# A change to a kernel

A Trainium2 kernel in raw Bass. Each change is traced through the code before it is run; then its result is given, and at the end why.

## The inputs

From the reference program:

~~~python
kernel_name = 'mk_adaln_d1_jaxref_r8_39fba8'
_drawn_inputs = setup_inputs
def setup_inputs(seed: int=0):
    np.random.seed(seed)
    _w = jnp.asarray
    def _L0_attn_setup():
        import jax, jax.numpy as jnp
        import numpy as np
        N_HEADS = 16
        def _alibi_causal_mask(T, n_heads, dtype):
            slopes = (1.0 / jnp.power(2.0, jnp.arange(1, n_heads + 1, dtype=dtype)))[:, None, None]
            idx = jnp.arange(T)
            rel = (idx[None, :] - idx[:, None]).astype(dtype)
            alibi = jnp.tril(rel)
            causal = jnp.where(idx[None, :] > idx[:, None], -jnp.inf, 0.0).astype(dtype)
            return (alibi + causal)[None, :, :] * slopes
        key = jax.random.key(seed)
        ks = jax.random.split(key, 5)
        B, T, C = (2, 256, 128)
        scale = 0.02
        return {'x': jax.random.normal(ks[0], (B, T, C), dtype=jnp.float32), 'W_attn': jax.random.normal(ks[1], (C, 3 * C), dtype=jnp.float32) * scale, 'b_attn': jax.random.normal(ks[2], (3 * C,), dtype=jnp.float32) * scale, 'W_proj': jax.random.normal(ks[3], (C, C), dtype=jnp.float32) * scale, 'b_proj': jax.random.normal(ks[4], (C,), dtype=jnp.float32) * scale}
    _L0_attn_in = _L0_attn_setup()
    def _L0_ffn_setup():
        import jax, jax.numpy as jnp
        import numpy as np
        B, S, D, F_DIM, E, TOPK = (2, 128, 128, 512, 8, 2)
        key = jax.random.key(seed)
        k0, k1, k2, k3 = jax.random.split(key, 4)
        hidden_states = jax.random.normal(k0, (B, S, D), dtype=jnp.float32)
        router_w = jax.random.normal(k1, (E, D), dtype=jnp.float32) * 0.02
        w1 = jax.random.normal(k2, (E, F_DIM, D), dtype=jnp.float32) * 0.02
        w2 = jax.random.normal(k3, (E, D, F_DIM), dtype=jnp.float32) * 0.02
        expert_scale = jnp.ones((E,), dtype=jnp.float32)
        return {'hidden_states': hidden_states, 'router_w': router_w, 'w1': w1, 'w2': w2, 'expert_scale': expert_scale}
    _L0_ffn_in = _L0_ffn_setup()
    _L0_c = _w((lambda *s: np.random.randn(*s).astype(np.float32) * 0.05)(1, 128))
    _L0_wmod = _w((lambda *s: np.random.randn(*s).astype(np.float32) * 0.05)(128, 6 * 128) * 128 ** (-0.5))
    _d = {'L0_attn_x': _L0_attn_in['x'], 'L0_attn_W_attn': _L0_attn_in['W_attn'], 'L0_attn_b_attn': _L0_attn_in['b_attn'], 'L0_attn_W_proj': _L0_attn_in['W_proj'], 'L0_attn_b_proj': _L0_attn_in['b_proj'], 'L0_ffn_router_w': _L0_ffn_in['router_w'], 'L0_ffn_w1': _L0_ffn_in['w1'], 'L0_ffn_w2': _L0_ffn_in['w2'], 'L0_ffn_expert_scale': _L0_ffn_in['expert_scale'], 'L0_c': _L0_c, 'L0_wmod': _L0_wmod}
    _x0 = _d['L0_attn_x']
    _d['L0_attn_x'] = jax.random.normal(jax.random.fold_in(jax.random.key(seed), 1), (1, 2048, 128), dtype=_x0.dtype)
    del _x0
    return _d
def setup_inputs(seed=0):
    import zlib
    import numpy as np
    out = dict(_drawn_inputs(seed))
    spreads = {'L0_ffn_expert_scale': (1.0, 0.6)}
    factors = {'L0_attn_W_attn': 8.0,
     'L0_attn_b_attn': 8.0,
     'L0_attn_W_proj': 8.0,
     'L0_attn_b_proj': 8.0,
     'L0_ffn_router_w': 7.208,
     'L0_ffn_w1': 6.346,
     'L0_ffn_w2': 6.311,
     'L0_c': 5.332,
     'L0_wmod': 5.65}
    for name, (base, spread) in spreads.items():
        noise = np.random.default_rng([zlib.crc32(name.encode()), seed]).standard_normal(out[name].shape)
        drawn = base * np.exp(spread * noise) if base else spread * noise
        out[name] = jnp.asarray(drawn.astype(out[name].dtype))
    for name, factor in factors.items():
        out[name] = (out[name] * factor).astype(out[name].dtype)
    return out
~~~

## The kernel

This version passes the check below. Parts that the changes do not touch are left out, as marked.

~~~python
from contextlib import ExitStack
import numpy as np
import concourse.bass as bass
from concourse import mybir
T, C, H, D = 2048, 128, 16, 8
P = 128
NT = T // P
CW = 512
NC_ = T // CW
TPC = CW // P
HG = 4
G = H // HG
E, F, TOPK = 8, 512, 2
# ... lines 14 to 63 stand in the diff
    return rows_
PLAN = {first: plan(first) for first in (True, False)}
def turns(p, first, last):
# ... lines 67 to 82 left out
PROJECT = {19: 0, 21: 1, 27: 2}
# ... lines 84 to 91 left out
def take(e, s, n):
    e.wait_ge(s, n)
    e.sem_inc(s, -n)
class Own:
# ... lines 96 to 101 left out
    def wait(self, n=None):
        self.e.wait_ge(self.s, self.n if n is None else n)
# ... lines 104 to 107 left out
def build(nc, a):
    fp32, bf16, fp32r = mybir.dt.float32, mybir.dt.bfloat16, mybir.dt.float32r
    ALU, ACT, AX = mybir.AluOpType, mybir.ActivationFunctionType, mybir.AxisListType
    ds = bass.ds
    with ExitStack() as ctx:
        def sb(name, shape, dt=fp32):
            return ctx.enter_context(nc.sbuf_tensor(name, shape, dt))
        def under(name, shape, dt=fp32):
            with nc.sbuf_tensor(name, shape, dt) as t:
                return t
        def sem(name):
# ... lines 119 to 125 stand in the diff
        wproj = sb("wproj_sb", [P, G, C])
        ccol = sb("ccol", [P, 1])
        probs = under("probs", [P, 2, HG, CW])
        hs_lo = sb("hs_lo", [P, 2, FC, CW], fp32r)
        early = probs[:, :, :, :].rearrange("p k h t -> p (k h t)")
# ... lines 131 to 149 left out
        h_hi = sb("h_hi", [P, T], fp32r)
        w1_hi = sb("w1_hi", [P, E * F], fp32r)
        q32 = sb("q32", [P, 2, CW])
        res = sb("res", [P, 2, CW])
# ... lines 154 to 174 stand in the diff
        yB = res[:, :, :].rearrange("p k (b q) -> p k b q", q=32)
        late = pieces[:, :, :, :, :].rearrange("p a b c t -> p (a b c t)").bitcast(fp32)
# ... lines 177 to 185 left out
        rank = sb("rank", [P, NT, E])
        hot = sb("hot", [P, 2, NT, E])
# ... lines 188 to 209 stand in the diff
        silu_c, silbc_s, mod_ps, gate_s = sem("silu_c"), sem("silbc_s"), sem("mod_ps"), sem("gate_s")
        var_s, rstd_s, xn_s, xT_ps, hT_s = sem("var_s"), sem("rstd_s"), sem("xn_s"), sem("xT_ps"), sem("hT_s")
        qk_ps, v_ps, q32_s, v_s, piece_s = sem("qk_ps"), sem("v_ps"), sem("q32_s"), sem("v_s"), sem("piece_s")
        piece_out = [sem(f"piece_out{c}") for c in range(NC_)]
        aug0_in = [sem(f"aug0_in{c}") for c in range(NC_)]
        aug_in, aug_free, const_in = sem("aug_in"), sem("aug_free"), [sem("const_in0"), sem("const_in1")]
        s1_ready, s1_free = sem("s1_ready"), sem("s1_free")
        nmax_s, nmp_s = sem("nmax_s"), sem("nmp_s")
        s2_ready, exp_done = sem("s2_ready"), sem("exp_done")
# ... lines 219 to 224 stand in the diff
        w2_dve, lo_s, back_s, acc_s = sem("w2_dve"), sem("lo_s"), sem("back_s"), sem("acc_s")
        ct_ps, ct_s, ct_out, cb_used, comb_s = sem("ct_ps"), sem("ct_s"), sem("ct_out"), sem("cb_used"), sem("comb_s")
        cb_in = [sem(f"cb_in{e}") for e in range(E)]
        hhi_s = sem("hhi_s")
        w1_s, hlo_s = sem("w1_s"), sem("hlo_s")
        lg_ps, lg_s, pe_s, d_s, ed_s = sem("lg_ps"), sem("lg_s"), sem("pe_s"), sem("d_s"), sem("ed_s")
        up_ready, hs_ready, y_ready, y_free = (sem(n) for n in ("up_ready", "hs_ready", "y_ready", "y_free"))
# ... lines 232 to 309 stand in the diff
                sp.dma_start(comb_dram[n, :, :].rearrange("n e p -> (n e) p"), combT[:, :]).then_inc(ct_out, 16)
                sp.wait_ge(ct_out, 16 * (k + 1))
            def load_weights(c, first):
                for e in range(E):
                    if not first:
                        take(sp, cb_used, 1)
                    src = comb_dram[ds(c * TPC, TPC), e, :].unsqueeze(0).to_broadcast([P, TPC, P])
                    sp.dma_start(combB[e].rearrange("p (n t) -> p n t", n=TPC), src).then_inc(cb_in[e], 16)
            def store_output(c):
                take(sp, out_s, 1)
                sp.dma_start(o_v[:, ds(c * TPC, TPC), :], x_sb[:, ds(c * TPC, TPC), :]).then_inc(stored, 16)
# ... lines 321 to 331 left out
        def _(pe):
            mm = nc.tensor.matmul
# ... lines 334 to 349 left out
            for c in range(NC_):
# ... lines 351 to 363 left out
                if c == 0:
                    pe.wait_ge(silbc_s, 1)
                    pe.wait_ge(modc_s, 1)
                    for n, m in enumerate((2, 5)):
# ... lines 368 to 374 stand in the diff
            def project(c, i):
                if i == 0:
                    pe.wait_ge(yn_s, NC_ * (G - 1) + c + 1)
                    pe.wait_ge(wp_s, 1)
                    if 0 < c < NC_ - 1:
                        pe.wait_ge(x2_s, c)
                t = (TPC * c + i) * P
                for g in range(G):
                    last = mm(banks(c)[0][:, i * C:(i + 1) * C], yn[:, g * T + t:g * T + t + P], wproj[:, g, :], start=(g == 0), stop=(g == G - 1))
                if i == TPC - 1:
                    last.then_inc(pj_ps, 1)
# ... lines 386 to 390 left out
            def logits(c):
# ... lines 392 to 395 left out
                for i in range(TPC):
                    t = (TPC * c + i) * P
                    last = mm(banks(c)[2][:, i * E:(i + 1) * E], hT[:, t:t + P], rwT[:, :], start=True, stop=True)
                last.then_inc(lg_ps, 1)
            def turn_weights(k):
                pe.wait_ge(comb_s, k + 1)
# ... lines 402 to 447 stand in the diff
                        pe.wait_ge(*freed[k])
                def value_products(p):
                    j, kbs = STEPS[p - 1]
                    pe.wait_ge(exp_done, HG * p)
                    if kbs[0] == 0:
                        take(pe, yT_pe, 1)
                    if kbs[0] == TPC * j:
                        take(pe, v_ready, 1)
                    at_ = 0
                    for kb in kbs:
                        w = width(j, kb)
                        for hh in range(HG):
                            ins = mm(pv[32 * hh:32 * hh + 32, CW - w:CW], v_cur[:, kb, hh, :], probs[:, (p - 1) % 2, hh, at_:at_ + w],
                                     start=(kb == 0), stop=(p == START[j + 1]), skip_group_check=True)
                            if hh == 0 and (p - 1 == 0 or (p - 1 - START[3] in (4, 8, 12))):
# ... lines 463 to 468 stand in the diff
                            pass1(TSTART[u + 1] + SETTLE)
# ... lines 470 to 498 stand in the diff
                        for way, do in ((TURN, turn_late), (LOGITS, logits)):
                            if p in way:
                                do(way[p])
                        if p == WEIGHTS_AT:
# ... lines 503 to 523 stand in the diff
            pe.wait_ge(lraw_s, NC_ - 1)
            pe.sem_inc(lo_s, RING1)
            pe.sem_inc(y_free, 2)
# ... lines 527 to 531 left out
            def chunk(t0, number):
                def down(e):
                    pe.wait_ge(lo_s, RING1 + FC * (e + 1))
# ... lines 535 to 571 left out
        def _(dve):
            own = Own(dve, dve_s)
# ... lines 574 to 584 left out
            def scale_tokens(c):
                dve.wait_ge(rstd_s, NC_ + c + 1)
# ... lines 587 to 593 left out
            dve.wait_ge(mod_ps, 1)
            own.inc(nc.vector.tensor_scalar(modc[:, 1:4:2], b1[:, 3, 1:4:2], 1.0, None, ALU.add))
# ... lines 596 to 602 stand in the diff
                dve.wait_ge(v_ps, c + 1)
                nc.vector.tensor_tensor(v_all[:, TPC * c:TPC * (c + 1), :], b1[:, 2, :].rearrange("p (b c) -> p b c", b=TPC),
                                        bv_bc[:, None, :].to_broadcast([P, TPC, C]), ALU.add).then_inc(v_s, 1)
            def gates():
# ... lines 607 to 610 left out
                own.wait()
                own.inc(nc.vector.tensor_tensor(gabs[:, :, :], g_ps, gabs[:, :, :], ALU.max))
                own.wait()
                own.inc(nc.vector.tensor_scalar(gabs[:, :, :], gabs[:, :, :], 0.25, None, ALU.max))
                own.wait()
                nc.vector.scalar_tensor_tensor(gate[:, :, :], gsgn[:, :, :], -1.0, gabs[:, :, :], ALU.add, ALU.mult).then_inc(gate_s, 1)
            for c in range(NC_):
# ... lines 618 to 626 stand in the diff
                    nc.vector.tensor_tensor(pieces[:, c % 2, n, 2, :], res[:, n, :], pieces[:, c % 2, n, 1, :], ALU.subtract).then_inc(piece_s, 1)
                if c < NC_ - 1:
                    biased_values(c)
# ... lines 630 to 636 stand in the diff
                mine.inc(nc.vector.transpose(yB[:, k, :, :].rearrange("p b q -> p (b q)"), yT[:, k, :]))
                mine.wait()
                nc.vector.reciprocal(rl[:, k, :], yB[:, k, :, D]).then_inc(rl_s, 1)
# ... lines 640 to 644 left out
            def group(first, last):
                n_task, at = 0, 0 if first else LEAD
                for p in range(-1, NSTEP):
# ... lines 648 to 654 left out
                    if last:
# ... lines 656 to 658 left out
                                do(way[p])
                        if p == WEIGHTS_AT:
# ... lines 661 to 677 stand in the diff
                            mine.wait()
                            nc.vector.tensor_reduce(nmax[:, j % 2, :, :].rearrange("p r h -> p (r h)"), part[:, j % 2, :, 0:j + 1], AX.X, ALU.max,
                                                    negate=True).then_inc(nmax_s, 1)
                dve.sem_inc(s1_ready, -n_task)
                mine.reset()
            V = nc.vector
            def step(ins):
                own.inc(ins)
                own.wait()
# ... lines 687 to 702 left out
            def route(k, part):
# ... lines 704 to 730 left out
                if part == 3:
# ... lines 732 to 735 left out
                    for b in range(TOPK):
                        step(V.tensor_tensor(hot[:, b, n, :], hot[:, b, n, :], wtop[:, b, n].unsqueeze(2).to_broadcast(wide), ALU.mult))
                    step(V.tensor_tensor(comb[:, n, :], hot[:, 0, n, :], hot[:, 1, n, :], ALU.add))
                    V.tensor_tensor(comb[:, n, :], comb[:, n, :], scale_bc[:, None, :].to_broadcast(wide), ALU.mult).then_inc(comb_s, 1)
# ... lines 740 to 749 stand in the diff
                own.inc(V.tensor_copy(w2_hi[:, n, :], w2T[:, n, :]))
                own.wait()
                V.tensor_tensor(w2_lo[:, n, :], w2T[:, n, :], w2_hi[:, n, :].bitcast(fp32), ALU.subtract).then_inc(w2_dve, 1)
# ... lines 753 to 764 left out
            def chunk(t_last, number):
                def add(e):
# ... lines 767 to 811 left out
        def _(act):
# ... lines 813 to 816 left out
            own = Own(act, act_s)
# ... lines 818 to 859 left out
            def group(first, last):
                n2 = 0
                def turned(u, n2):
                    act.wait_ge(s2_ready, n2)
                    copy = nc.scalar.activation(rows[:, u % 2, :], b2[0:3 * HG, (n2 - 1) % RING2, 0:CW // 2].bitcast(bf16), ACT.Copy)
                    if first and u == 0:
                        own.inc(copy)
                        own.wait()
                        send_rows(act, 0, 0)
                    else:
                        copy.then_inc(rows_s, 1)
                for u in turns(-1, first, last):
                    n2 += 1
                    turned(u, n2)
                for p in range(NSTEP + 1):
                    if p < NSTEP:
                        w = PASS2[p] // HG
                        if p >= 2:
                            act.wait_ge(pv_done, p - 1)
                        for hh in range(HG):
                            n2 += 1
                            act.wait_ge(s2_ready, n2)
                            nc.scalar.activation(probs[:, p % 2, hh, 0:w], b2[:, (n2 - 1) % RING2, 0:w], ACT.Exp).then_inc(exp_done, 1)
                        for u in turns(p, first, last):
                            n2 += 1
                            turned(u, n2)
                    if last and p in TURN:
                        features(TURN[p], 1)
                    if last and p in ROUTE_EXP:
                        route_exp(0, ROUTE_EXP[p])
                    if p in START[1:]:
                        j = START.index(p) - 1
                        act.wait_ge(pv_done, p)
                        nc.scalar.activation(yT[:, j % 2, :], pv[:, :], ACT.Copy).then_inc(yT_dve, 1)
                        nc.scalar.activation(tick[:, 8 + j:9 + j], ident[:, 0:1], ACT.Copy).then_inc(yT_pe, 1)
# ... lines 895 to 902 stand in the diff
                    e, f = divmod(n, FC)
                    if number == 0 and f == 0 and LAST_WAY.get(e) == "turn":
# ... lines 905 to 911 left out
                act.sem_inc(up_ready, -E * FC)
            chunk(0)
            chunk(1)
            with act.Fori(2, NC_):
                chunk(None)
# ... lines 917 to 930 stand in the diff
                pool.wait_ge(var_s, norms[0])
                n = slice(TPC * c, TPC * (c + 1))
                own.inc(nc.gpsimd.tensor_scalar(rstd[:, n], mv[:, n, 1], EPS, None, ALU.add))
                own.wait()
                if setup:
                    own.inc(nc.gpsimd.tensor_tensor(rstd[:, n], rstd[:, n], neg_half[:, 0:TPC], ALU.pow))
                    own.wait()
                    own.inc(nc.gpsimd.tensor_tensor(nmr[:, n], rstd[:, n], mv[:, n, 0], ALU.mult))
                    own.wait()
                    nc.gpsimd.tensor_scalar(nmr[:, n], nmr[:, n], -1.0, None, ALU.mult).then_inc(rstd_s, 1)
                else:
                    nc.gpsimd.tensor_tensor(rstd[:, n], rstd[:, n], neg_half[:, 0:TPC], ALU.pow).then_inc(rstd_s, 1)
# ... lines 943 to 960 stand in the diff
                b = slice(TPC * q, TPC * (q + 1))
                src = v_all[:, b, ds(g * HG * D, HG * D)].rearrange("p b (h d) -> p b h d", d=D)
                nc.gpsimd.tensor_copy(v_cur[:, b, :, 0:D], src).then_inc(v_ready, 1)
# ... lines 964 to 985 left out
            def group(g, first, last):
                for p in range(-1, NSTEP + 1):
                    for u in turns(p, first, last):
                        cut_maxima(u)
                    if p == 1:
                        take(pool, v_used, 1)
                        values(3, g)
                    if last and p in PROJECT:
                        deviation(PROJECT[p])
                    for base, j in NORM_AT:
                        if not (first and j == 3):
                            if p == base + 1:
                                spread(j)
                            if p == base + 3:
                                normal(j, g - 1 if j == 3 else g)
                    for q in range(3):
                        if p == START[3] + TPC * (q + 1) + 1:
                            take(pool, v_used, 1)
                            if not last:
                                values(q, g + 1)
                    if last and p in HIGH:
                        c = HIGH[p]
                        pool.wait_ge(hT_s, NC_ + c + 1)
                        t = slice(CW * c, CW * (c + 1))
                        nc.gpsimd.tensor_copy(h_hi[:, t], hT[:, t]).then_inc(hhi_s, 1)
                    if last and p in W1_AT:
                        e = W1_AT.index(p)
                        if e == 0:
                            pool.wait_ge(late_in, 5 * 16)
                        w = slice(e * F, (e + 1) * F)
                        own.inc(nc.gpsimd.tensor_copy(w1_hi[:, w], w1T[:, w]))
                        own.wait()
# ... lines 1018 to 1025 stand in the diff
            for e in range(2, E):
                n = slice(e * FC, (e + 1) * FC)
                own.inc(nc.gpsimd.tensor_copy(w2_hi[:, n, :], w2T[:, n, :]))
                own.wait()
                nc.gpsimd.tensor_tensor(w2_lo[:, n, :], w2T[:, n, :], w2_hi[:, n, :].bitcast(fp32), ALU.subtract).then_inc(w2_pool, 1)
                if e == 3:
                    deviation(NC_ - 1)
def kernel(L0_attn_x, L0_attn_W_attn, L0_attn_b_attn, L0_attn_W_proj, L0_attn_b_proj, L0_ffn_router_w, L0_ffn_w1, L0_ffn_w2,
# ... lines 1034 to 1039 left out
    wproj = np.zeros((HG, 32, G, C), f32)
    wproj[:, 0:D] = np.asarray(L0_attn_W_proj).reshape(G, HG, D, C).transpose(1, 2, 0, 3)
    wproj[0, D, 0] = np.asarray(L0_attn_b_proj)
    slope = (2.0 ** -np.arange(1, H + 1)).astype(f32)[:, None]
    t = np.arange(T)
    one = np.ones((H, T), f32)
    alibi = np.stack([np.stack([-P * slope * (t // P), one, -slope * (t % P), one]),
                      np.stack([one, P * slope * (t // P), one, slope * (t % P)])]).astype(ml_dtypes.bfloat16)
    q, k = np.arange(P)[:, None], np.arange(P)[None, :]
    mask = np.zeros((P, CW), f32)
# ... lines 1050 to 1076 left out
~~~

## The check

Each version is built for the chip and then run in the instruction-level simulator with its race detector on. The run must end, and the outputs must be finite and agree with the reference within bounds. A version can fail by a data race, a semaphore race, a deadlock, NaN or inf, wrong values, a read of memory that it has not written, or a refusal by the build. The simulator fills memory that was never written with NaN and refuses most reads of bytes that still belong to an earlier tile.

## Change 1, to the kernel above

~~~diff
--- before.py
+++ after.py
@@ -14,50 +14,50 @@
 FC = F // P
 EPS = 1e-5
 BIG = -1e30
-PAIR = 3 * D
-ALIBI0 = 3 * PAIR
-MAX0 = 93
+PAIRS = HG // 2
+HALF = P // 2
+PRODUCTS = 6
+ALIBI0 = PRODUCTS * D
+MAX0 = ALIBI0 + 4
 ROWS1, ROWS2 = MAX0, MAX0 + 3
-PAD0 = 64
 STEPS = [(j, kbs) for j in range(NC_) for kbs in [[kb] for kb in range(TPC * j)] + [[TPC * j], [TPC * j + 1, TPC * j + 3], [TPC * j + 2]]]
 NSTEP = len(STEPS)
 START = [[s[0] for s in STEPS].index(j) for j in range(NC_)] + [NSTEP]
-TASKS = [(j, c, r, hh) for j in range(NC_) for c in range(j + 1) for r in range(TPC) for hh in range(HG)]
-TSTART = [TPC * HG * j * (j + 1) // 2 for j in range(NC_ + 1)]
+TASKS = [(j, c, r, b) for j in range(NC_) for c in range(j + 1) for r in range(TPC) for b in range(PAIRS)]
+TSTART = [TPC * PAIRS * j * (j + 1) // 2 for j in range(NC_ + 1)]
 NTASK = len(TASKS)
-LEAD = 88
-FIRST_LEAD = 14
-SETTLE = 7
-VALUES_AFTER = {True: 2, False: 3}
-SECTION = 4
+LEAD = 44
+FIRST_LEAD = 7
+SETTLE = 4
 RING1, RING2 = 4, 3
+SLOTS = 2
 def width(j, sb):
     return CW - P * max(0, sb - TPC * j)
-OVER = 60
+OVER = 80
 PASS2 = [HG * sum(width(j, kb) for kb in kbs) for j, kbs in STEPS]
 PASS2_END = [sum(PASS2[:p]) for p in range(NSTEP + 1)]
 def task_width(k):
     j, c, r, _ = TASKS[k % NTASK]
     return (r + 1) * P if c == j else CW
 def vector_work(k):
-    return sum(task_width(i) + OVER for i in range(k))
+    return sum(2 * task_width(i) + OVER for i in range(k))
 def plan(first):
     if first:
-        knots = [(PASS2_END[START[j]], vector_work(TSTART[j + 1] + SETTLE + (12 if j else FIRST_LEAD))) for j in range(NC_)]
+        knots = [(PASS2_END[START[j]], vector_work(TSTART[j + 1] + SETTLE + (6 if j else FIRST_LEAD))) for j in range(NC_)]
         knots.append((PASS2_END[NSTEP], vector_work(NTASK + LEAD)))
     else:
         knots = [(0, vector_work(LEAD)), (PASS2_END[NSTEP], vector_work(NTASK + LEAD))]
     k, rows_ = 0 if first else LEAD, []
     for p in range(NSTEP):
         row = []
-        for hh in range(HG):
-            x = PASS2_END[p] + hh * PASS2[p] // HG
+        for b in range(PAIRS):
+            x = PASS2_END[p] + b * PASS2[p] // PAIRS
             for (x0, y0), (x1, y1) in zip(knots, knots[1:]):
                 if x0 <= x <= x1:
                     want = y0 + (y1 - y0) * (x - x0) / (x1 - x0)
             while k < NTASK + LEAD and vector_work(k + 1) <= want:
                 k += 1
-            if p == NSTEP - 1 and hh == HG - 1:
+            if p == NSTEP - 1 and b == PAIRS - 1:
                 k = NTASK + LEAD
             row.append(k)
         rows_.append(row)
@@ -119,7 +119,8 @@
             return ctx.enter_context(nc.semaphore(name))
         x_sb = sb("x_sb", [P, NT, C])
         ident = sb("ident_sb", [P, P])
-        mask = sb("mask_sb", [P, CW])
+        acc = sb("acc", [P, CW])
+        tmp = sb("tmp", [P, CW])[:, :]
         wqkv = sb("wqkv", [P, 3 * C])
         bqk = sb("bqk", [P, 2])
         bv_bc = sb("bv_bc", [P, C])
@@ -154,21 +155,23 @@
         pieces = sb("pieces", [P, 2, 2, 3, CW], bf16)
         v_all = xn
         v_cur = sb("v_cur", [P, NT, HG, 32])
-        q_aug = under("q_aug", [P, 2 * HG * T], bf16)
         w1T = under("w1T_sb", [P, E * F])
         w1_lo = sb("w1_lo", [P, E * F], fp32r)
-        w2_hi = sb("w2_hi", [P, E * FC, C], fp32r)
-        k_aug = under("k_aug", [P, 2 * HG * T], bf16)
         w2T = under("w2T_sb", [P, E * FC, C])
         w2_lo = sb("w2_lo", [P, E * FC, C], fp32r)
+        q_aug = under("q_aug", [P, 2, PAIRS, T], bf16)
+        w2_hi = sb("w2_hi", [P, E * FC, C], fp32r)
+        k_aug = under("k_aug", [P, 2, PAIRS, T], bf16)
         hs_hi = sb("hs_hi", [P, 2, FC, CW], fp32r)
         part = sb("part", [P, 2, TPC * HG, NC_])
-        junk = sb("junk", [P, RING1, CW], bf16)
         nmax = sb("nmax", [P, 2, TPC, HG])
         nres = sb("nres", [P, 2, TPC, HG])
         nmp = sb("nmp", [P, 2, TPC, 3, HG], bf16)
         identb = sb("identb", [P, P], bf16)
-        maskT = sb("maskT_sb", [P, P], bf16)
+        diag32 = early[:, 12 * C:16 * C].rearrange("p (a h k) -> p a h k", a=2, h=2)
+        identh = sb("identh", [P, 2, P], bf16)
+        maskQ = sb("maskQ", [P, 2, P], bf16)
+        maskT = sb("maskT_sb", [P, 2, P], bf16)
         rows = sb("rows", [3 * HG, 2, CW], bf16)
         tick = sb("tick", [P, 32])
         yT = q32
@@ -188,22 +191,18 @@
         wtop = sb("wtop", [P, 2, NT])
         comb = sb("comb", [P, NT, E])
         hs = probs
-        acc = mask
-        tmp = junk[:, :, :].rearrange("p a t -> p (a t)").bitcast(fp32)[:, 0:CW]
         combT = sb("combT", [2 * TPC * E, P])
         combB = [yn[:, (e // 2) * T + (e % 2) * CW:(e // 2) * T + (e % 2) * CW + CW] for e in range(E)]
         b1 = ctx.enter_context(nc.psum_tensor("b1", [P, RING1, CW], fp32))
         b2 = ctx.enter_context(nc.psum_tensor("b2", [P, RING2, CW], fp32))
         pv = ctx.enter_context(nc.psum_tensor("pv", [P, CW], fp32))
-        q_dram = nc.dram_tensor("q_scratch", (3, P, 3, T), bf16, kind="Internal").ap()
+        q_dram = nc.dram_tensor("q_scratch", (P, PRODUCTS, T), bf16, kind="Internal").ap()
         comb_dram = nc.dram_tensor("comb_scratch", (NT, E, P), fp32, kind="Internal").ap()
-        k_dram = nc.dram_tensor("k_scratch", (P, 3, T), bf16, kind="Internal").ap()
+        k_dram = nc.dram_tensor("k_scratch", (P, PRODUCTS, T), bf16, kind="Internal").ap()
         x_in = [sem(f"x_in{c}") for c in range(NC_)]
         c_in, wmod_in, w_in, mask_in, late_in = sem("c_in"), sem("wmod_in"), sem("w_in"), sem("mask_in"), sem("late_in")
         res_s, piece2_s = sem("res_s"), sem("piece2_s")
         modc_s, bqk_s, gate_ps = sem("modc_s"), sem("bqk_s"), sem("gate_ps")
-        kpad_set = sem("kpad_set")
-        pad_set = [sem("pad_set0"), sem("pad_set1")]
         dve_s, act_s, pool_s = sem("dve_self"), sem("act_self"), sem("pool_self")
         dve_g, pool_g = sem("dve_group"), sem("pool_group")
         rB_s, rT_s = sem("rB_s"), sem("rT_s")
@@ -219,6 +218,7 @@
         rows_s, rows_in = sem("rows_s"), [sem("rows_in0"), sem("rows_in1")]
         pv_done, yT_pe, yT_dve, rl_s, yn_s = sem("pv_done"), sem("yT_pe"), sem("yT_dve"), sem("rl_s"), sem("yn_s")
         v_used, v_ready = sem("v_used"), sem("v_ready")
+        masks_s = sem("masks_s")
         wp_s, w2_pool = sem("wp_s"), sem("w2_pool")
         pj_ps, x2_s = sem("pj_ps"), sem("x2_s")
         lraw_s = sem("lraw_s")
@@ -232,78 +232,79 @@
         out_s, stored = sem("out_s"), sem("stored")
         x_v = a["x"].rearrange("(n p) c -> p n c", p=P)
         o_v = a["out"].rearrange("(n p) c -> p n c", p=P)
-        qa4 = q_aug[:, :].rearrange("r (b h t) -> r b h t", b=2, h=HG)
-        ka4 = k_aug[:, :].rearrange("r (b h t) -> r b h t", b=2, h=HG)
         block = ctx.enter_context(nc.Block())
         def load_stack(e, g, buf, c0, c1, done):
             t0, t1 = c0 * CW, c1 * CW
-            for i in range(3):
-                src = q_dram[i].rearrange("(h d) j t -> h (d j) t", d=D)
-                e.dma_start(qa4[PAIR * i:PAIR * (i + 1), ds(buf, 1), :, t0:t1].rearrange("r b h t -> r (b h) t"),
-                            src[ds(g * HG, HG), :, t0:t1].rearrange("h r t -> r h t")).then_inc(done, 16)
-                src = k_dram.rearrange("(h d) j t -> h (d j) t", d=D)
-                e.dma_start(ka4[PAIR * i:PAIR * (i + 1), ds(buf, 1), :, t0:t1].rearrange("r b h t -> r (b h) t"),
-                            src[ds(g * HG, HG), :, t0:t1].rearrange("h r t -> r h t")).then_inc(done, 16)
+            for half in range(2):
+                rows_ = slice(HALF * half, HALF * half + ALIBI0)
+                for aug, dram in ((q_aug, q_dram), (k_aug, k_dram)):
+                    src = dram.rearrange("(g b s d) p t -> g s (d p) b t", b=PAIRS, s=2, d=D)
+                    e.dma_start(aug[rows_, buf, :, t0:t1], src[g, half, :, :, t0:t1]).then_inc(done, 16)
         def load_alibi(e, g, buf, done):
-            for k, aug in enumerate((qa4, ka4)):
-                e.dma_start(aug[ALIBI0:ALIBI0 + 4, ds(buf, 1), :, :].rearrange("r b h t -> r (b h) t"),
-                            a["alibi"][k].rearrange("r h t -> r h t")[:, ds(g * HG, HG), :]).then_inc(done, 16)
+            for half in range(2):
+                rows_ = slice(HALF * half + ALIBI0, HALF * half + MAX0)
+                for k, aug in enumerate((q_aug, k_aug)):
+                    src = a["alibi"][k].rearrange("r (g b s) t -> g s r b t", b=PAIRS, s=2)
+                    e.dma_start(aug[rows_, buf, :, :], src[g, half]).then_inc(done, 16)
         def send_rows(e, u, buf):
             t0 = (u % NC_) * CW
             for i in range(3):
-                dst = qa4[MAX0 + i:MAX0 + i + 1, ds(buf, 1), :, t0:t0 + CW]
-                e.dma_start(dst.rearrange("r b h t -> r (b h) t"),
-                            rows[HG * i:HG * (i + 1), u % 2, :]).then_inc(rows_in[u % 2], 16)
+                for half in range(2):
+                    row = HALF * half + MAX0 + i
+                    n = HG * i + PAIRS * half
+                    e.dma_start(q_aug[row:row + 1, buf, :, t0:t0 + CW], rows[n:n + PAIRS, u % 2, :]).then_inc(rows_in[u % 2], 16)
         @block.sync
         def _(sp):
             loads = [(x_sb[:, TPC * c:TPC * (c + 1), :], x_v[:, TPC * c:TPC * (c + 1), :], x_in[c]) for c in range(NC_)]
             loads[1:1] = [(ident[:, :], a["ident"], w_in), (wqkv[:, :], a["wqkv"], w_in), (bqk[:, :], a["bqk"], w_in),
                           (bv_bc[:, :], a["bv"].to_broadcast([P, C]), w_in)]
-            loads += [(mask[:, :], a["mask"], mask_in), (maskT[:, :], a["maskT"], mask_in), (wproj[:, :, :], a["wproj"], mask_in)]
+            for half in range(2):
+                k = slice(HALF * half, HALF * half + HALF)
+                for dst, src in ((diag32[k, 0, :, :], a["ident"]), (diag32[k, 1, :, :], a["mask"][:, CW - P:CW]), (maskT[k, :, :], a["maskT"])):
+                    loads.append((dst, src.rearrange("(h p) k -> p h k", h=2), mask_in))
+            loads.append((wproj[:, :, :], a["wproj"], mask_in))
             for dst, src, done in loads:
                 sp.dma_start(dst, src).then_inc(done, 16)
             def constant_rows(k):
-                sp.wait_ge(pad_set[k], k + 1)
-                sp.wait_ge(kpad_set, 1)
                 load_alibi(sp, k, k, const_in[k])
-                sp.dma_start(ka4[MAX0:MAX0 + 3, k, :, :], a["ones3"]).then_inc(const_in[k], 16)
+                for half in range(2):
+                    sp.dma_start(k_aug[HALF * half + MAX0:HALF * half + ROWS2, k, :, :], a["ones3"][:, 0:PAIRS, :]).then_inc(const_in[k], 16)
             constant_rows(0)
             for c in range(NC_ + 1):
                 if c < NC_:
                     sp.wait_ge(piece_s, 2 * (c + 1))
-                    for i in range(3):
-                        sp.dma_start(q_dram[i, :, 0:3 - i, c * CW:(c + 1) * CW], pieces[:, c % 2, 0, i:3, :]).then_inc(piece_out[c], 16)
-                        if i:
-                            sp.dma_start(q_dram[i, :, 3 - i:3, c * CW:(c + 1) * CW], pieces[:, c % 2, 0, 0:i, :]).then_inc(piece_out[c], 16)
-                    sp.dma_start(k_dram[:, :, c * CW:(c + 1) * CW], pieces[:, c % 2, 1, :, :]).then_inc(piece_out[c], 16)
+                    t = slice(c * CW, (c + 1) * CW)
+                    q_p, k_p = pieces[:, c % 2, 0, :, :], pieces[:, c % 2, 1, :, :]
+                    sp.dma_start(q_dram[:, 0:3, t], q_p[:, 0:1, :].to_broadcast([P, 3, CW])).then_inc(piece_out[c], 16)
+                    sp.dma_start(q_dram[:, 3:5, t], q_p[:, 1:2, :].to_broadcast([P, 2, CW])).then_inc(piece_out[c], 16)
+                    sp.dma_start(q_dram[:, 5:6, t], q_p[:, 2:3, :]).then_inc(piece_out[c], 16)
+                    sp.dma_start(k_dram[:, 0:3, t], k_p).then_inc(piece_out[c], 16)
+                    sp.dma_start(k_dram[:, 3:5, t], k_p[:, 0:2, :]).then_inc(piece_out[c], 16)
+                    sp.dma_start(k_dram[:, 5:6, t], k_p[:, 0:1, :]).then_inc(piece_out[c], 16)
                 if c:
                     sp.wait_ge(piece_out[c - 1], 6 * 16)
                     load_stack(sp, 0, 0, c - 1, c, aug0_in[c - 1])
             def group(g, first, last):
                 for p in range(-1, NSTEP):
-                    if p == 0 and not last:
+                    if p == (START[1] if first else 0) and not last:
                         take(sp, aug_free, 1)
-                        nxt = g + 1
-                        buf = nxt % 2 if first else sp.snap(nxt % 2)
-                        load_stack(sp, nxt, buf, 0, NC_, aug_in)
+                        load_stack(sp, g + 1, (g + 1) % 2, 0, NC_, aug_in)
                         if not first:
-                            load_alibi(sp, nxt, buf, aug_in)
+                            load_alibi(sp, g + 1, (g + 1) % 2, aug_in)
                     for u in turns(p, first, last):
                         if first and u == 0:
                             continue
                         take(sp, rows_s, 1)
-                        gu = g + u // NC_
-                        send_rows(sp, u, gu % 2 if isinstance(gu, int) else sp.snap(gu % 2))
+                        send_rows(sp, u, (g + u // NC_) % 2)
             constant_rows(1)
             for dst, src in ((rwT[:, :], a["rwT"]), (tri8[:, :, :], a["tri8"]), (scale_bc[:, :], a["scale"].to_broadcast([P, E]))):
                 sp.dma_start(dst, src).then_inc(late_in, 16)
             group(0, True, False)
-            with sp.Fori(1, G - 1) as g:
-                group(g, False, False)
-            take(sp, aug_free, 1)
+            group(1, False, False)
             for dst, src in ((w1T[:, :], a["w1T"]), (w2T[:, :, :], a["w2T"])):
                 sp.dma_start(dst, src).then_inc(late_in, 16)
-            group(G - 1, False, True)
+            group(2, False, False)
+            group(3, False, True)
             def store_weights(k):
                 sp.wait_ge(ct_s, k + 1)
                 n = slice(2 * TPC * k, 2 * TPC * (k + 1))
@@ -368,7 +369,8 @@
                         last = mm(b1[:, 3, n * C:(n + 1) * C], silbc[:, :], wmod[:, m * C:(m + 1) * C], start=True, stop=True)
                     last.then_inc(gate_ps, 1)
             pe.wait_ge(gate_s, 1)
-            pe.wait_ge(mask_in, 3 * 16)
+            pe.wait_ge(mask_in, 7 * 16)
+            pe.wait_ge(masks_s, 2)
             pe.sem_inc(yT_pe, 1)
             def banks(c):
                 return (b1[:, 0, :], b1[:, 1, :], b1[:, 2, :]) if c < NC_ - 1 else (pv[:, :], b2[:, 2, :], pv[:, :])
@@ -402,46 +404,52 @@
                 out = b1[:, 3, :] if k == 0 else pv[:, :]
                 nc.tensor.transpose(out[0:2 * TPC * E, 0:P], comb[:, 2 * TPC * k:2 * TPC * (k + 1), :], ident[:, :]).then_inc(ct_ps, 1)
             def group(g, first, last):
-                cur = 0 if first else 1 if last else pe.snap(g % 2)
-                nxt = 1 if first else None if last else pe.snap(1 - cur)
                 n_task = [0]
                 at = [0 if first else LEAD]
                 freed = []
                 n_exp = [0]
-                def stack(aug, n, buf, hh, t, w):
-                    if isinstance(buf, int):
-                        return aug[0:n, buf, hh, t:t + w]
-                    return aug[0:n, ds(buf, 1), hh, t:t + w].rearrange("r b t -> r (b t)")
+                def mask_out(pair, at_, table, cols):
+                    for h, (c0, c1) in enumerate(cols):
+                        for half in range(2):
+                            k = slice(HALF * half, HALF * half + HALF)
+                            ins = mm(pair[half][:, at_ + c0:at_ + c1], identh[k, h, :], table[k, h, c0:c1], start=False, stop=True, skip_group_check=True)
+                    return ins
                 def pass1(upto):
                     while at[0] < upto:
                         k = at[0]
-                        j, c, r, hh = TASKS[k % NTASK]
-                        off = cur if k < NTASK else nxt
+                        j, c, r, b = TASKS[k % NTASK]
+                        buf = (g + k // NTASK) % 2
                         if first and k < NTASK and k == TSTART[j]:
-                            pe.wait_ge(aug0_in[j], 6 * 16)
+                            pe.wait_ge(aug0_in[j], 4 * 16)
                         if first and k == 0:
-                            pe.wait_ge(const_in[0], 3 * 16)
+                            pe.wait_ge(const_in[0], 6 * 16)
                         if k == NTASK:
-                            take(pe, aug_in, (6 if first else 8) * 16)
+                            take(pe, aug_in, (4 if first else 8) * 16)
                             if first:
-                                pe.wait_ge(const_in[1], 3 * 16)
+                                pe.wait_ge(const_in[1], 6 * 16)
                         n_task[0] += 1
                         pe.wait_ge(s1_free, n_task[0])
                         w = (r + 1) * P if c == j else CW
-                        mm(b1[:, k % RING1, 0:w], stack(qa4, ROWS1, off, hh, j * CW + r * P, P), stack(ka4, ROWS1, off, hh, c * CW, w),
-                           start=True, stop=True).then_inc(s1_ready, 1)
+                        pair = [b1[:, 2 * (k % SLOTS) + half, :] for half in range(2)]
+                        for half in range(2):
+                            n = slice(HALF * half, HALF * half + ROWS1)
+                            t = j * CW + r * P
+                            ins = mm(pair[half][:, 0:w], q_aug[n, buf, b, t:t + P], k_aug[n, buf, b, c * CW:c * CW + w], start=True, stop=True)
+                        if c == j:
+                            ins = mask_out(pair, r * P, maskQ, ((0, P), (HALF, P)))
+                        ins.then_inc(s1_ready, 1)
                         at[0] += 1
                 def turn(u):
                     take(pe, nmp_s, 1)
                     slot = len(freed) % RING2
-                    wait_slot()
+                    wait_slot(0)
                     out = b2[0:3 * HG, slot, 0:CW // 2].bitcast(bf16)
                     for i in range(TPC):
                         last_ = nc.tensor.transpose(out[:, i * P:(i + 1) * P], nmp[:, u % 2, i, :, :], identb[:, :])
                     last_.then_inc(s2_ready, 1)
                     freed.append(None)
-                def wait_slot():
-                    k = len(freed) - RING2
+                def wait_slot(ahead):
+                    k = len(freed) + ahead - RING2
                     if k >= 0:
                         if freed[k] is None:
                             k += 1
@@ -463,6 +471,26 @@
                                 ins.then_inc(v_used, 1)
                         at_ += w
                     ins.then_inc(pv_done, 1)
+                def scores(p, b):
+                    j, kbs = STEPS[p]
+                    for half in range(2):
+                        wait_slot(half)
+                    pair = [b2[:, (len(freed) + half) % RING2, :] for half in range(2)]
+                    at_ = 0
+                    for kb in kbs:
+                        w = width(j, kb)
+                        done = []
+                        for half in range(2):
+                            n = slice(HALF * half, HALF * half + ROWS2)
+                            done.append(mm(pair[half][:, at_:at_ + w], k_aug[n, g % 2, b, kb * P:kb * P + P], q_aug[n, g % 2, b, (j + 1) * CW - w:(j + 1) * CW],
+                                           start=True, stop=True))
+                        if kb >= TPC * j:
+                            done = [mask_out(pair, at_, maskT, ((0, HALF), (0, P)))]
+                        at_ += w
+                    done[-1].then_inc(s2_ready, 2)
+                    for half in range(2):
+                        n_exp[0] += 1
+                        freed.append((exp_done, n_exp[0]))
                 def step(p):
                     if p == 0:
                         for u in turns(-1, first, last):
@@ -470,29 +498,19 @@
                             turn(u)
                     if p < NSTEP:
                         j, kbs = STEPS[p]
-                        for hh in range(HG):
-                            pass1(min(PLAN[first][p][hh], NTASK) if last else PLAN[first][p][hh])
-                            if p == START[j] and hh == 0:
-                                take(pe, rows_in[j % 2], 3 * 16)
-                            wait_slot()
-                            bank, at_ = b2[:, len(freed) % RING2, :], 0
-                            for kb in kbs:
-                                w, diag = width(j, kb), kb >= TPC * j
-                                ins = mm(bank[:, at_:at_ + w], stack(ka4, ROWS2, cur, hh, kb * P, P), stack(qa4, ROWS2, cur, hh, (j + 1) * CW - w, w),
-                                         start=True, stop=True)
-                                if diag:
-                                    ins = mm(bank[:, at_:at_ + P], identb[:, :], maskT[:, :], start=False, stop=True, skip_group_check=True)
-                                at_ += w
-                            ins.then_inc(s2_ready, 1)
-                            n_exp[0] += 1
-                            freed.append((exp_done, n_exp[0]))
+                        for b in range(PAIRS):
+                            pass1(min(PLAN[first][p][b], NTASK) if last else PLAN[first][p][b])
+                            if p == START[j] and b == 0:
+                                take(pe, rows_in[j % 2], 6 * 16)
+                            scores(p, b)
                             if last and p in PROJECT:
-                                if p == min(PROJECT) and hh == 0:
+                                if p == min(PROJECT) and b == 0:
                                     assert at[0] == NTASK
-                                    pe.wait_ge(s1_free, n_task[0] + RING1)
-                                project(PROJECT[p], hh)
-                            if p >= 1 and hh == VALUES_AFTER[last]:
-                                value_products(p)
+                                    pe.wait_ge(s1_free, n_task[0] + SLOTS)
+                                for half in range(2):
+                                    project(PROJECT[p], 2 * b + half)
+                        if p >= 1:
+                            value_products(p)
                         for u in turns(p, first, last):
                             turn(u)
                     if last:
@@ -503,21 +521,17 @@
                             turn_weights(0)
                     if p == NSTEP:
                         value_products(p)
-                for p0 in range(0, NSTEP + 1, SECTION):
-                    with ExitStack() as part_:
-                        if not (first or last):
-                            part_.enter_context(pe.Fori(0, 1))
-                        for p in range(p0, min(p0 + SECTION, NSTEP + 1)):
-                            step(p)
+                for p in range(NSTEP + 1):
+                    step(p)
                 pe.sem_inc(s1_free, -n_task[0])
                 pe.sem_inc(exp_done, -n_exp[0])
             pe.sem_inc(aug_free, 1)
             group(0, True, False)
             pe.sem_inc(aug_free, 1)
-            with pe.Fori(1, G - 1) as g:
-                group(g, False, False)
-                pe.sem_inc(aug_free, 1)
-            group(G - 1, False, True)
+            group(1, False, False)
+            pe.sem_inc(aug_free, 1)
+            group(2, False, False)
+            group(3, False, True)
             pe.wait_ge(late_in, 5 * 16)
             pe.wait_ge(w1_s, E)
             pe.wait_ge(hlo_s, NC_ - 1)
@@ -596,7 +610,6 @@
             nc.vector.tensor_copy(modc[:, 0:4:2], b1[:, 3, 0:4:2]).then_inc(modc_s, 1)
             dve.wait_ge(w_in, 4 * 16)
             nc.vector.tensor_scalar(bqk[:, 0:1], bqk[:, 0:1], D ** -0.5, None, ALU.mult).then_inc(bqk_s, 1)
-            nc.vector.memset(k_aug[PAD0:ROWS2, 0:HG * T].bitcast(mybir.dt.uint32), 0).then_inc(kpad_set, 1)
             statistics(2, True)
             statistics(3, True)
             def biased_values(c):
@@ -618,9 +631,8 @@
                 for n in range(2):
                     dve.wait_ge(q32_s, 2 * c + n + 1)
                     nc.vector.tensor_tensor(res[:, n, :], q32[:, n, :], pieces[:, c % 2, n, 0, :], ALU.subtract).then_inc(res_s, 1)
-                    if c == NC_ - 1:
-                        dve.sem_inc(s1_free, 1)
                 if c == NC_ - 1:
+                    dve.sem_inc(s1_free, 1)
                     biased_values(c)
                 for n in range(2):
                     dve.wait_ge(piece2_s, 2 * c + n + 1)
@@ -630,7 +642,7 @@
                 if c == 0:
                     gates()
             dve.wait_ge(v_s, NC_)
-            dve.sem_inc(s1_free, RING1 - 2)
+            dve.sem_inc(s1_free, 1)
             def norm_a(j):
                 take(dve, yT_dve, 1)
                 k = j % 2
@@ -661,17 +673,13 @@
                             keep_weights(0)
                     while at < upto:
                         k = at % NTASK
-                        j, c, r, hh = TASKS[k]
+                        j, c, r, b = TASKS[k]
                         n_task += 1
                         dve.wait_ge(s1_ready, n_task)
-                        dst = part[:, j % 2, r * HG + hh, c:c + 1]
-                        if c == j:
-                            w = (r + 1) * P
-                            nc.vector.tensor_tensor_reduce(out=junk[:, k % RING1, 0:w], in0=b1[:, k % RING1, 0:w], in1=mask[:, CW - w:CW],
-                                                           scale=1.0, scalar=3 * BIG, op0=ALU.add, op1=ALU.max,
-                                                           accum_out=dst).then_inc(s1_free, 1)
-                        else:
-                            nc.vector.tensor_reduce(dst, b1[:, k % RING1, :], AX.X, ALU.max).then_inc(s1_free, 1)
+                        w = (r + 1) * P if c == j else CW
+                        slot = 2 * (k % SLOTS)
+                        dst = part[:, j % 2, :, c].rearrange("p (r s b) -> p r s b", s=2, b=PAIRS)[:, r, :, b]
+                        nc.vector.tensor_reduce(dst, b1[:, slot:slot + 2, 0:w], AX.X, ALU.max).then_inc(s1_free, 1)
                         at += 1
                         if k + 1 == TSTART[j + 1]:
                             mine.inc(nc.vector.memset(tick[:, 0:1], 0.0))
@@ -740,10 +748,10 @@
             def keep_weights(k):
                 dve.wait_ge(ct_ps, k + 1)
                 V.tensor_copy(combT[:, :], (b1[:, 3, :] if k == 0 else pv[:, :])[0:2 * TPC * E, 0:P]).then_inc(ct_s, 1)
-            dve.wait_ge(mask_in, 3 * 16)
+            dve.wait_ge(mask_in, 7 * 16)
             group(True, False)
-            with dve.Fori(1, G - 1):
-                group(False, False)
+            group(False, False)
+            group(False, False)
             group(False, True)
             def split_w2(e):
                 n = slice(e * FC, (e + 1) * FC)
@@ -895,8 +903,8 @@
                 act.sem_inc(s2_ready, -n2)
                 act.sem_inc(pv_done, -NSTEP)
             group(True, False)
-            with act.Fori(1, G - 1):
-                group(False, False)
+            group(False, False)
+            group(False, False)
             group(False, True)
             def chunk(number):
                 for n in range(E * FC):
@@ -917,14 +925,6 @@
         @block.gpsimd
         def _(pool):
             own = Own(pool, pool_s)
-            u32 = mybir.dt.uint32
-            half = HG * T
-            def clear_pads(k):
-                pool.wait_ge(rstd_s, norms[0])
-                own.wait()
-                for aug in (q_aug, k_aug)[:k + 1]:
-                    nc.gpsimd.memset(aug[PAD0:ROWS2, k * half:(k + 1) * half].bitcast(u32), 0).then_inc(pad_set[k], 1)
-                pool.wait_ge(pad_set[k], k + 1)
             norms = [0]
             def deviation(c, setup=False):
                 norms[0] += 1
@@ -943,18 +943,19 @@
             own.inc(nc.gpsimd.memset(neg_half[:, :], -0.5))
             deviation(0, True)
             deviation(1, True)
-            clear_pads(0)
             pool.wait_ge(w_in, 4 * 16)
             own.inc(nc.gpsimd.tensor_copy(identb[:, :], ident[:, :]))
+            own.wait()
+            pool.wait_ge(mask_in, 7 * 16)
+            nc.gpsimd.tensor_copy(identh[:, :, :], diag32[:, 0, :, :]).then_inc(masks_s, 1)
+            nc.gpsimd.tensor_copy(maskQ[:, :, :], diag32[:, 1, :, :]).then_inc(masks_s, 1)
             deviation(2, True)
             deviation(3, True)
             own.inc(nc.gpsimd.memset(v_cur[:, :, :, :], 0.0))
             own.wait()
             own.inc(nc.gpsimd.memset(v_cur[:, :, :, D:2 * D], 1.0))
             pool.wait_ge(v_s, NC_)
-            clear_pads(1)
             pool.wait_ge(gate_s, 1)
-            pool.wait_ge(mask_in, 3 * 16)
             nc.gpsimd.tensor_tensor(wproj[:, :, :], wproj[:, :, :], gate[:, 0:1, :].to_broadcast([P, G, C]), ALU.mult).then_inc(wp_s, 1)
             own.wait()
             def values(q, g):
@@ -1018,8 +1019,8 @@
                         nc.gpsimd.tensor_tensor(w1_lo[:, w], w1T[:, w], w1_hi[:, w].bitcast(fp32), ALU.subtract).then_inc(w1_s, 1)
                 mine.reset()
             group(0, True, False)
-            with pool.Fori(1, G - 1) as g:
-                group(g, False, False)
+            group(1, False, False)
+            group(2, False, False)
             group(G - 1, False, True)
             spread(3)
             normal(3, G - 1)
~~~

### Trace

1. Hunks in order.
 - Constants: tasks become head pairs (NTASK 80, LEAD 44, SETTLE 4, SLOTS 2), and PLAN rows have 2 entries.
 - SBUF: `mask` and `junk` go; `acc`, `tmp`, `identh`, `maskQ`, two-half `maskT` and `diag32` (in `early`) come. q_aug/k_aug shrink and move under w2_hi/hs_hi.
 - DRAM scratch holds 6 products. pad semaphores go, masks_s comes.
 - SP: new stack, alibi, row and mask loads with new counts; loops unrolled.
 - PE: two-half matmuls, `mask_out`, `scores`, value products after both pairs.
 - DVE: 2 credits, one two-bank reduce per task. Pool: pads removed, masks copied. ACT: unrolled.

2. Space and overlays. q_aug is 2*2*2048*2 = 16 KiB, equal to w2_hi (32*128*4); k_aug equals hs_hi. w1T/w1_lo and w2T/w2_lo now stand alone. The four late buffers still total 64 KiB. Removed: 2 + 4 KiB; added: 4 KiB + 1.25 KiB. SBUF use shrinks.

3. Does `w1T`/`w2T` loading without `take(sp, aug_free, 1)` overwrite operands? Those bytes no longer belong to q_aug or k_aug, so no. PE gives aug_free three times (before group 0, after 0, after 1) and SP takes it in groups 0, 1, 2. Each take finds its buffer idle: for the second and third, value_products(NSTEP) waited for every exp, hence for every score.

4. w2_hi over q_aug: experts 0-3 cover buf 0, last read in group 2; experts 4-7 cover buf 1. Pool writes experts 4-7 after `normal(3, G - 1)`, which depends on the last value products. Closed.

5. Are matmul rows all written, now that no pad is cleared? Stack rows 0..47, alibi 48..51, maxima/ones 52..54, each plus 64*half. Pass 1 reads 52 rows, scores read 55. Both k buffers get `ones3` by constant_rows. No pad row is read.

6. Products. q slots are q0,q0,q0,q1,q1,q2; k slots are k0,k1,k2,k0,k1,k0. Both use row d*6+p. The three dropped products are the smallest pieces. Head = 4g+2b+s in stack and alibi alike.

7. DMA counts. mask_in: 6+1 = 7, waited as 7*16. const_in: 4+2 = 6. aug0_in: 4. aug_in: 4 for first, 8 later. piece_out: 6. rows_in: 3*2 = 6. All waits agree.

8. Masks. diag32[p,a,h,k] holds row 64h+p on both halves. `identh[k,h,:].T @ table` places table row p at output row 64h+p. maskQ skips columns 0..63 for queries 64..127, rightly, and maskT skips queries 64..127 for keys 0..63, rightly. The score matmul has `start=True`, so the bits are set and `start=False` adds. In the two-block step the second start clears only bits, after the first block is finished.

9. Row tiles in one bank: half 0 (partitions 0-63) writes only pair[0], half 1 only pair[1], for masks too. No bank mixes row tiles while in flight. The Trainium skill's PSUM page calls two row tiles in one bank a collision. A b2 bank changes half only after an exp frees it.

10. diag32 lives in probs. Pool reads it after mask_in; PE waits `masks_s, 2` before any score; ACT writes probs only after s2_ready. The other users of `early` are in left-out lines. identh and maskQ each have their own increment, and identb precedes them through own.wait.

11. b1 credits. The first comes after q32_s reaches 8, so banks 0 and 1 are evacuated. The second comes after v_s 4, and bank 3 was read by gates before gate_s. Tasks 0 and 1 use banks 0-1 and 2-3. Task 2 waits s1_free 3, given by the reduce of task 0. NTASK 80 is even, so DVE's k%2 matches PE's for k = 80..123. At p=19 PE waits n_task+2, which DVE's total meets.

12. Maxima order. dst index is r*4+s*2+b, so nmax is s-major; rows are taken from HG*i+2*half, two at a time, and go to that half's b = 0,1. Consistent. The reduce takes [P,2,w] to [P,2], a VectorE read of two banks, which the Trainium skill's advanced details page allows.

13. Ring of three b2 slots. Group 0: the turn is index 0. scores(0,0) uses 1 and 2. scores(0,1) has len 3: ahead 0 finds None, takes index 1 (exp 1); ahead 1 takes index 1. Slots 0 and 1 are free then. Could `freed[k]` be None twice running? Only with adjacent turns; their thresholds (12, 28, 52, 84, 92, 108) fall in different steps. The last group turns none beyond 84.

14. Deadlock over that ring: scores(p,1) needs exp (p,0). ACT needs pv_done p-1 for it, issued at the end of PE step p-1. value_products(p) needs exps through p-1, already scored. At START, ACT's yT copy needs pv_done p, given at step p before the next take of yT_pe. No cycle.

15. Plan order. Non-first: work(44)=39872, cycle 76032. START[3] at 57% gives about 83478, above 77888 for task 84, and START[2] gives 59998, above 48192 for task 52. Rows are sent before taken. Turn 5 at 100800 comes after START[3], so rows_in[1] is not filled early. First group: targets 34, 58, 90 at the starts, above 28, 52, 84. At p=19, 80124 exceeds 76032, so the assertion holds.

16. s2_ready rises by 2 at the last matmul of the pair. The Trainium skill's TensorE page says matmuls complete in program order, so both banks are ready. The Trainium skill says compute semaphores step by 1; whether a step of 2 is refused is not shown, and the wait counts agree with it.

17. Unrolling: the indices become integers, which group 0 already used. The code that indexes PLAN in turns and in DVE's group is left out.

18. Weighing: no fault follows from the printed lines. The riskiest access is the shared bank pair with late mask accumulation; `ins.then_inc(s1_ready, 1)` on the last mask matmul closes it. Residual risk is the step of 2 and the unseen use of `early`. The forecast is a pass.

Verdict before the run: it passes the check (chance of passing: 80 in 100).

### Result

The version passed the check. It also gave the right result on a Trainium2 chip.

## Why change 1 passed

A near version failed with a data race:

~~~text
PsumBankConflict: PSUM bank conflict (core 0): PE WRITE(b1) and the earlier PE WRITE(b1) both use PSUM bank 0, partitions 0-31, and nothing orders them: the earlier instruction is PE instruction #49 and engine PE is only synchronized with PE instructions through #42. PSUM collision: two Tensor Engine matmuls from different row tiles (stationary operands at SBUF partitions 0 and 64, tiling mode 64x128) write the same PSUM bank quadrant (partitions 0-127 and 0-127) without ordering. The PE array runs different row tiles of one tiling mode concurrently; on trn2 this is NRT error 1004 (PSUM_COLLISION) at 4 or more fp32 columns per matmul and silently wrong sums at 1-2 columns.
[cut]
~~~

From that version to this one (the hunks that bear on the fault; 2 others are left out):

~~~diff
--- before.py
+++ after.py
@@ -169,7 +169,8 @@
         nmp = sb("nmp", [P, 2, TPC, 3, HG], bf16)
         identb = sb("identb", [P, P], bf16)
-        mask32 = sb("mask_sb", [P, P])
-        maskQ = sb("maskQ", [P, P], bf16)
-        maskT = sb("maskT_sb", [P, P], bf16)
+        diag32 = early[:, 12 * C:16 * C].rearrange("p (a h k) -> p a h k", a=2, h=2)
+        identh = sb("identh", [P, 2, P], bf16)
+        maskQ = sb("maskQ", [P, 2, P], bf16)
+        maskT = sb("maskT_sb", [P, 2, P], bf16)
         rows = sb("rows", [3 * HG, 2, CW], bf16)
         tick = sb("tick", [P, 32])
@@ -258,5 +259,9 @@
             loads[1:1] = [(ident[:, :], a["ident"], w_in), (wqkv[:, :], a["wqkv"], w_in), (bqk[:, :], a["bqk"], w_in),
                           (bv_bc[:, :], a["bv"].to_broadcast([P, C]), w_in)]
-            loads += [(mask32[:, :], a["mask"][:, CW - P:CW], mask_in), (maskT[:, :], a["maskT"], mask_in), (wproj[:, :, :], a["wproj"], mask_in)]
+            for half in range(2):
+                k = slice(HALF * half, HALF * half + HALF)
+                for dst, src in ((diag32[k, 0, :, :], a["ident"]), (diag32[k, 1, :, :], a["mask"][:, CW - P:CW]), (maskT[k, :, :], a["maskT"])):
+                    loads.append((dst, src.rearrange("(h p) k -> p h k", h=2), mask_in))
+            loads.append((wproj[:, :, :], a["wproj"], mask_in))
             for dst, src, done in loads:
                 sp.dma_start(dst, src).then_inc(done, 16)
@@ -404,9 +409,9 @@
                 freed = []
                 n_exp = [0]
-                def mask_out(banks_, at_, table):
-                    for turn_ in range(2):
+                def mask_out(pair, at_, table, cols):
+                    for h, (c0, c1) in enumerate(cols):
                         for half in range(2):
-                            k = slice(HALF * (half ^ turn_), HALF * (half ^ turn_) + HALF)
-                            ins = mm(banks_[half][:, at_:at_ + P], identb[k, :], table[k, :], start=False, stop=True, skip_group_check=True)
+                            k = slice(HALF * half, HALF * half + HALF)
+                            ins = mm(pair[half][:, at_ + c0:at_ + c1], identh[k, h, :], table[k, h, c0:c1], start=False, stop=True, skip_group_check=True)
                     return ins
                 def pass1(upto):
@@ -432,5 +437,5 @@
                             ins = mm(pair[half][:, 0:w], q_aug[n, buf, b, t:t + P], k_aug[n, buf, b, c * CW:c * CW + w], start=True, stop=True)
                         if c == j:
-                            ins = mask_out(pair, r * P, maskQ)
+                            ins = mask_out(pair, r * P, maskQ, ((0, P), (HALF, P)))
                         ins.then_inc(s1_ready, 1)
                         at[0] += 1
@@ -481,5 +486,5 @@
                                            start=True, stop=True))
                         if kb >= TPC * j:
-                            done = [mask_out(pair, at_, maskT)]
+                            done = [mask_out(pair, at_, maskT, ((0, HALF), (0, P)))]
                         at_ += w
                     done[-1].then_inc(s2_ready, 2)
@@ -942,6 +947,7 @@
             own.inc(nc.gpsimd.tensor_copy(identb[:, :], ident[:, :]))
             own.wait()
-            pool.wait_ge(mask_in, 3 * 16)
-            nc.gpsimd.tensor_copy(maskQ[:, :], mask32[:, :]).then_inc(masks_s, 1)
+            pool.wait_ge(mask_in, 7 * 16)
+            nc.gpsimd.tensor_copy(identh[:, :, :], diag32[:, 0, :, :]).then_inc(masks_s, 1)
+            nc.gpsimd.tensor_copy(maskQ[:, :, :], diag32[:, 1, :, :]).then_inc(masks_s, 1)
             deviation(2, True)
             deviation(3, True)
~~~

The place that could most easily break is the diagonal mask added into the two pass 1 banks. Scores for half 0 come from partitions 0 to 63 into `pair[0]`, and for half 1 from 64 to 127 into `pair[1]`. `mask_out` keeps that split: `k = slice(HALF * half, HALF * half + HALF)` selects both `identh[k, h, :]` and `table[k, h, c0:c1]`. Both query halves of the mask are reached from one row tile, because `identh` and the tables hold, on each partition half, the rows of both 64-row blocks (`rearrange("(h p) k -> p h k", h=2)`).

The near version sliced by `HALF * (half ^ turn_)`. With `turn_` 1, `pair[0]` was written from partitions 64 to 127, after score and mask matmuls from partitions 0 to 63. The message names two PE writes to b1, bank 0, "stationary operands at SBUF partitions 0 and 64". It gives only #49, so the exact pair is likely a crossed mask matmul and an earlier one of the other row tile.

The deciding rule is in the message and in the Trainium skill's PSUM page: matmuls of different row tiles of one tiling mode must not write one bank quadrant unordered. This version passed in the simulator and gave the right result on the chip.

The trace in hindsight. Step 9 decided it: "half 0 (partitions 0-63) writes only pair[0]", masks included, which is exactly what the near version broke. Step 8 correctly worked out the doubled tables that make it possible. The recounts hold: 80 tasks, 39872, 76032, 83478, 80124, and 100800 for turn 5. Step 18 names `ins.then_inc(s1_ready, 1)` as the closing line, which protects the VectorE read; the row tiles are kept apart by the slice in step 9. Steps 10, 13, 15 and 17 rest partly on left-out lines: the other users of `early`, the body of `turns`, and DVE's use of PLAN. The result settles those for this run, and step 16's doubt: `then_inc(s2_ready, 2)` was accepted.

To carry over. When a change splits matmuls into row tiles at partitions 0 and 64, list for each PSUM bank quadrant the start partition of every stationary operand that writes it unordered in one tiling mode, late mask accumulations included, and check that all lie in one row tile.
